# A change to a kernel

A Trainium2 kernel in raw Bass. Each change is traced through the code before it is run; then its result is given, and at the end why.

## The inputs

The reference program's inputs, by name, type and shape:

~~~text
L0_attn_x: float32 [16, 256, 128]
L0_attn_W_qkv: float32 [128, 384]
L0_attn_ln_gamma: float32 [8]
L0_attn_ln_beta: float32 [8]
L0_attn_W_proj: float32 [128, 128]
L0_attn_b_proj: float32 [128]
L0_ffn_Wqkv: float32 [6, 128, 3072]
L0_ffn_q_scale: float32 [6, 64]
L0_ffn_k_scale: float32 [6, 64]
L0_ffn_Wo: float32 [6, 1024, 128]
L0_ffn_ln_g: float32 [6, 128]
L0_ffn_ln_b: float32 [6, 128]
L0_ffn_W1: float32 [6, 128, 682]
L0_ffn_b1: float32 [6, 682]
L0_ffn_W2: float32 [6, 341, 128]
L0_ffn_b2: float32 [6, 128]
~~~

## The kernel

This version passes the check below. Parts that the changes do not touch are left out, as marked.

~~~python
import numpy as np
import concourse.bass as bass
from concourse import mybir
from contextlib import ExitStack
F32 = mybir.dt.float32
F32R = mybir.dt.float32r
I32 = mybir.dt.int32
ALU = mybir.AluOpType
ACT = mybir.ActivationFunctionType
AX = mybir.AxisListType
P = 128
SEQS, LEN, DM = 16, 256, 128
TOKENS = SEQS * LEN
BLOCKS = LEN // P
TILES = TOKENS // P
W1N, H1, DH1 = 64, 16, 8
DEPTH, HEADS, DH, WIN = 6, 16, 64, 32
INNER = HEADS * DH
PAIRS = HEADS // 2
UNIT = 512
KEYS = 2 * WIN
RING = 4
NBLOCKS = SEQS * BLOCKS
NORMS = 2 * HEADS + BLOCKS
QK_SCALE = 8.0
LN_EPS = 1e-5
HID = int(DM * 4 * 2 / 3)
HTILE = [(0, 128), (128, 128), (256, HID - 256)]
DRAIN = 12
NEG = 3.0e38
LN_IN_SCALE = 65536.0
HALF_LOG = 5.545177444479562
def consts():
# ... lines 34 to 48 left out
    seen = (i % WIN <= j) & (j <= i % WIN + WIN)
    first = seen & ((i >= 2 * WIN) | (j >= WIN))
    mask = np.where(np.concatenate([first, seen, seen, seen], 1), 0.0, -NEG)
    ident = np.eye(P)
    own_head = (np.arange(P)[:, None] % W1N // DH1 == np.arange(H1 // 2)[None, :])
    small = np.concatenate([mask, ident, own_head], 1).astype(np.float32)
    return rot.reshape(P, -1), small
def build(nc, x_in, w_first, wqkv, wo, qkscale, fw1, fw2, vectors, c_rot, c_small, out):
    ctx = ExitStack()
    with ctx:
        def sb(name, shape, dt=F32):
            return ctx.enter_context(nc.sbuf_tensor(name, shape, dt))
        def sem(name):
            return ctx.enter_context(nc.semaphore(name))
        X1 = sb("X1", [P, TILES, DM])
        x1_kept = nc.dram_tensor("x1_kept", (P, TILES * DM), F32, kind="Internal").ap()
        xT = sb("xT", [P, TOKENS])
        rot = sb("rot", [P, 4, BLOCKS, DH])
        MW = BLOCKS * 2 * KEYS
        small = sb("small", [P, MW + P + H1 // 2])
        mask = small[:, 0:MW]
        ident = small[:, MW:MW + P]
# ... lines 71 to 95 left out
        qT = sb("qT", [P, PAIRS, 4, 2 * WIN])
        flat_x1 = X1[:, :, :].rearrange("p t c -> p (t c)")
        KT = PAIRS * (WIN + LEN)
        kT = flat_x1[:, 0:KT].rearrange("p (a k) -> p a k", a=PAIRS)
        oT = flat_x1[:, KT:KT + INNER].rearrange("p (a q) -> p a q", a=PAIRS)
        hid = flat_x1[:, KT + INNER:KT + INNER + 3 * LEN].rearrange("p (c q) -> p c q", c=3)
        VA = sb("VA", [P, RING, INNER])
        VB = sb("VB", [P, RING, INNER])
# ... lines 104 to 107 left out
        PT = sb("PT", [P, PAIRS, P])
# ... lines 109 to 117 left out
        PA0, PA1, PB, PC = (ctx.enter_context(nc.psum_tensor(f"pair{i}", [P, 1024], F32)) for i in range(4))
        banks = [x[:, k * 512:(k + 1) * 512] for x in (PA0, PA1, PB, PC) for k in range(2)]
        STEP = {
# ... lines 121 to 125 left out
        PER_SEQ = {
# ... lines 127 to 129 left out
        LOADS = ("wq_loaded", "qks_loaded", "wo_loaded", "fw1_loaded", "w2_loaded", "g_loaded", "b1_loaded", "b2_loaded")
        PARTS = ("wq_high", "wq_low_q", "wq_low_k", "wq_low_v", "tabled", "w1_high", "w1_ready")
        ONCE = ("x1_stored", "x1_back", "w_loaded", "c_loaded", "rot_loaded", "x_in0", "x_in1", "x_in2", "x_in3", "w_summed", "w_meant", "w_centred", "v_zeroed", "v_cleared")
        FIRST = {
            "a_stats": 1, "a_aggr": 1, "a_xn": 1, "a_xT_done": 1, "a_xT_kept": 1, "a_qkv_done": 1, "a_squared": 1, "a_v_kept": 2,
            "a_summed": 1, "a_eps": 2, "a_ln": 1, "a_seed": 1, "a_newton": 3, "a_normed": 1, "a_biased": 1, "a_qkn": 1,
            "a_qkT_done": 1, "a_q_kept": 1, "a_k_kept": 1, "a_spread": 1, "a_scored": 1, "a_maxed": 1, "a_shifted": 1,
            "a_exp": 1, "a_pT_done": 1, "a_pT_kept": 1, "a_pv_done": 1, "a_inverse": 1, "a_divided": 1, "a_oT_done": 1,
            "a_oT_kept": 1, "a_y_done": 1, "a_resid": 1, "a_stats2": 1, "a_aggr2": 1, "a_z": 1, "a_zT_done": 1, "a_zT_kept": 1,
        }
        S = {n: sem(n) for n in (*STEP, *PER_SEQ, *LOADS, *PARTS, *ONCE, *FIRST, "xf0", "xf1", "vb0", "vb1", "vb2", "vb3",
                                 "stored", "opened", "o_t", "o_sum", "zeroed", "emptied",
                                 "cleared", "waited")}
        def apart(e):
            e.sem_inc(S["waited"], 1)
        def give_ahead(e):
            e.sem_inc(S["x_done"], SEQS)
# ... lines 147 to 149 left out
        def x1_again(q):
            at = q % X1_RING * LEN
            return wq_raw[:, at:at + LEN].rearrange("p (b c) -> p b c", c=DM)
        def out_rows(q):
            return xT[:, q * LEN:(q + 1) * LEN].rearrange("p (b c) -> p b c", c=DM)
# ... lines 155 to 162 left out
        def bc(ap, n, inner):
            return ap.rearrange("p (n o) -> p n o", o=1).broadcast_to([P, n, inner])
        def rep(ap, n, inner):
            return ap.rearrange("p (o d) -> p o d", o=1).broadcast_to([P, n, inner])
        def h3(ap, d):
            return ap.rearrange("p (n d) -> p n d", d=d)
        V_ = nc.vector
        T_ = nc.tensor
        A_ = nc.scalar
        G_ = nc.gpsimd
        def mm(out, lhsT, rhs, start=True, stop=True, **k):
            return T_.matmul(out, lhsT, rhs, start=start, stop=stop, **k)
        def tr(out, in_, idn=None):
            return T_.transpose(out, in_, ident if idn is None else idn)
        HALF1 = H1 // 2
        WIDE1 = H1 * W1N
        NV = DH1 + 1
        NN = 2 * H1 + 2
        V_RING = 6
# ... lines 182 to 185 left out
        qT1 = own[:, 8 * P:10 * P].rearrange("p (r c) -> p r c", r=2)
        z1 = own[:, 10 * P:12 * P].rearrange("p (r c) -> p r c", r=2)
        sq1, kT1, o1, oT1 = own[:, 12 * P:14 * P], own[:, 14 * P:15 * P], own[:, 15 * P:16 * P], own[:, 16 * P:17 * P]
        wc = flat(ts[:, :, :])[:, 0:2 * P]
        w_mean = flat(ts[:, :, :])[:, 2 * P:2 * P + 2 * H1]
        v1 = flat(VA[:, :, :])[:, 0:V_RING * 2 * H1 * NV].rearrange("p (r w c) -> p r w c", r=V_RING, w=2)
        kx1 = flat(sq[:, :, :]).rearrange("p (r c) -> p r c", r=2)
        sx1 = Sx[:, :, :, :, :].rearrange("p r a w k -> p r (a w k)")
        pT1 = flat(PT[:, :, :])
        st = flat(f_tok[:, :, :, :])
        ss1, var1, ln1, y1, nt1 = st[:, 0:2 * H1], st[:, 40:40 + NN], st[:, 80:80 + NN], st[:, 120:120 + NN], st[:, 160:160 + NN]
        rn1 = st[:, 200:280].rearrange("p (r c) -> p r c", r=2)
        mv1 = st[:, 280:288].rearrange("p (r k c) -> p r k c", r=2, k=2)
        st6, st6b = st[:, 288:294], st[:, 296:302]
        mx1, rden1 = st[:, 304:304 + H1], st[:, 320:320 + H1]
        B_S, B_PT, B_IN, B_OUT = PB, PA1, banks[6], banks[7]
        xnT_b, qkT_b, zT_b = B_IN[:, 0:P], B_IN[:, P:3 * P], B_IN[:, 3 * P:4 * P]
        o_b = B_OUT[:, 0:H1 * NV].rearrange("p (n d) -> p n d", d=NV)
        oT_b, y_b = B_OUT[:, 2 * P:3 * P], B_OUT[:, 3 * P:4 * P]
        def qkv_b(i):
            return banks[i % 2]
        def nth(name, i, k=None):
            return FIRST[name] * i + (FIRST[name] if k is None else k)
        def tile(i):
            return 0 <= i < TILES
        def norm(s):
            return 0 <= s < TILES + 8
        LAST = TILES - 1
        def first_stage(e, step, begin, end):
            for s in range(begin, end):
                step(e, s)
        def prepare(dve):
            V_.memset(st[:, 0:336], 1.0)
            V_.memset(v1[:, :, :, :], 0.0).then_inc(S["v_zeroed"], 1)
            dve.wait_ge(S["v_zeroed"], 1)
            ones = v1[:, :, :, :].rearrange("p r w (n d) -> p r w n d", d=2 * NV)
            for r in range(V_RING):
                V_.memset(ones[0:W1N, r, :, :, DH1], 1.0)
                last = V_.memset(ones[W1N:P, r, :, :, NV + DH1], 1.0)
            last.then_inc(S["v_cleared"], 1)
            dve.wait_ge(S["w_loaded"], 16)
            V_.tensor_reduce(w_mean, h3(w_qkv[:, 0:2 * P], DH1), axis=AX.X, op=ALU.add).then_inc(S["w_summed"], 1)
            dve.wait_ge(S["w_summed"], 1)
            V_.tensor_scalar(w_mean, w_mean, 1.0 / DH1, None, ALU.mult).then_inc(S["w_meant"], 1)
            dve.wait_ge(S["w_meant"], 1)
            V_.tensor_tensor(h3(wc, DH1), h3(w_qkv[:, 0:2 * P], DH1), bc(w_mean, 2 * H1, DH1), ALU.subtract).then_inc(S["w_centred"], 1)
            dve.wait_ge(S["v_cleared"], 1)
        def first_dve(e, s):
            i = s - 7
            if tile(i):
                e.wait_ge(S["a_biased"], nth("a_biased", i))
                e.wait_ge(S["a_y_done"], nth("a_y_done", i))
                if tile(i + 1):
                    e.wait_ge(S["a_pv_done"], nth("a_pv_done", i + 1))
                V_.tensor_tensor(X1[:, i, :], y_b, X1[:, i, :], ALU.add).then_inc(S["a_resid"], 1)
            if norm(s - 1):
                e.wait_ge(S["a_eps"], nth("a_eps", s - 1))
            i = s - 2
            if tile(i):
                e.wait_ge(S["a_squared"], nth("a_squared", i))
                V_.tensor_reduce(ss1, h3(sq1, DH1), axis=AX.X, op=ALU.add).then_inc(S["a_summed"], 1)
            i = s - 7
            if tile(i):
                e.wait_ge(S["a_resid"], nth("a_resid", i))
                if tile(i - 1):
                    e.wait_ge(S["a_aggr2"], nth("a_aggr2", i - 1))
                V_.bn_stats(st6b, X1[:, i, :]).then_inc(S["a_stats2"], 1)
                e.wait_ge(S["a_stats2"], nth("a_stats2", i))
                if tile(i - 2):
                    e.wait_ge(S["a_z"], nth("a_z", i - 2))
                V_.bn_aggr(mv1[:, (s + 1) % 2, 1, :], st6b).then_inc(S["a_aggr2"], 1)
            i = s - 4
            if tile(i):
                e.wait_ge(S["a_scored"], nth("a_scored", i))
                if tile(i - 1):
                    e.wait_ge(S["a_shifted"], nth("a_shifted", i - 1))
                V_.tensor_reduce(mx1, h3(B_S[:, :], W1N), axis=AX.X, op=ALU.max).then_inc(S["a_maxed"], 1)
            i = s - 6
            if tile(i):
                e.wait_ge(S["a_pv_done"], nth("a_pv_done", i))
                if tile(i - 1):
                    e.wait_ge(S["a_divided"], nth("a_divided", i - 1))
                V_.reciprocal(rden1, o_b[:, :, DH1]).then_inc(S["a_inverse"], 1)
                e.wait_ge(S["a_inverse"], nth("a_inverse", i))
                if tile(i - 1):
                    e.wait_ge(S["a_oT_done"], nth("a_oT_done", i - 1))
                V_.tensor_tensor(h3(o1, DH1), o_b[:, :, 0:DH1], bc(rden1, H1, DH1), ALU.mult).then_inc(S["a_divided"], 1)
            i = s - 4
            if tile(i):
                e.wait_ge(S["a_maxed"], nth("a_maxed", i))
                if tile(i - 2):
                    e.wait_ge(S["a_pT_done"], nth("a_pT_done", i - 2))
                V_.tensor_tensor(h3(sx1[:, i % 2, :], W1N), h3(B_S[:, :], W1N), bc(mx1, H1, W1N),
                                 ALU.subtract).then_inc(S["a_shifted"], 1)
            i = s + 1
            if tile(i):
                if i % 8 == 0:
                    e.wait_ge(S[f"x_in{i // 8}"], 16)
                if tile(i - 1):
                    e.wait_ge(S["a_aggr"], nth("a_aggr", i - 1))
                V_.bn_stats(st6, X1[:, i, :]).then_inc(S["a_stats"], 1)
                e.wait_ge(S["a_stats"], nth("a_stats", i))
                if tile(i - 2):
                    e.wait_ge(S["a_xn"], nth("a_xn", i - 2))
                V_.bn_aggr(mv1[:, i % 2, 0, :], st6).then_inc(S["a_aggr"], 1)
            if norm(s):
                e.wait_ge(S["a_normed"], nth("a_normed", s))
            i = s
            if tile(i):
                if tile(i - 2):
                    e.wait_ge(S["a_xT_done"], nth("a_xT_done", i - 2))
                V_.tensor_scalar(xn[:, i % 2, :], X1[:, i, :], mv1[:, s % 2, 0, 0:1], rn1[:, s % 2, 2 * H1:2 * H1 + 1],
                                 ALU.subtract, ALU.mult).then_inc(S["a_xn"], 1)
            i = s - 2
            if tile(i):
                e.wait_ge(S["a_v_kept"], nth("a_v_kept", i))
                if tile(i - 2):
                    e.wait_ge(S["a_qkT_done"], nth("a_qkT_done", i - 2))
                V_.tensor_tensor(h3(qkn[:, i % 2, :], DH1), h3(qkv_b(i)[:, 0:2 * P], DH1), bc(rn1[:, s % 2, 0:2 * H1], 2 * H1, DH1),
                                 ALU.mult).then_inc(S["a_qkn"], 1)
            i = s - 8
            if tile(i):
                if tile(i - 2):
                    e.wait_ge(S["a_zT_done"], nth("a_zT_done", i - 2))
                V_.tensor_scalar(z1[:, i % 2, :], X1[:, i, :], mv1[:, s % 2, 1, 0:1], rn1[:, s % 2, 2 * H1 + 1:2 * H1 + 2],
                                 ALU.subtract, ALU.mult).then_inc(S["a_z"], 1)
        def first_pool(e, s):
            if norm(s):
                if tile(s - 2):
                    e.wait_ge(S["a_summed"], nth("a_summed", s - 2))
                if tile(s):
                    e.wait_ge(S["a_aggr"], nth("a_aggr", s))
                if tile(s - 8):
                    e.wait_ge(S["a_aggr2"], nth("a_aggr2", s - 8))
                if norm(s - 1):
                    e.wait_ge(S["a_normed"], nth("a_normed", s - 1))
                G_.tensor_scalar(var1[:, 0:2 * H1], ss1, LN_EPS, None, ALU.add).then_inc(S["a_eps"], 1)
                G_.tensor_scalar(var1[:, 2 * H1:NN], mv1[:, s % 2, :, 1], LN_EPS, None, ALU.add).then_inc(S["a_eps"], 1)
            i = s - 1
            if tile(i):
                e.wait_ge(S["a_xn"], nth("a_xn", i))
                G_.tensor_tensor(X1[:, i, :], X1[:, i, :], bias_out, ALU.add).then_inc(S["a_biased"], 1)
            if norm(s):
                e.wait_ge(S["a_seed"], nth("a_seed", s))
                G_.tensor_tensor(nt1, var1, y1, ALU.mult).then_inc(S["a_newton"], 1)
                e.wait_ge(S["a_newton"], nth("a_newton", s, 1))
                G_.tensor_tensor(nt1, nt1, y1, ALU.mult).then_inc(S["a_newton"], 1)
                e.wait_ge(S["a_newton"], nth("a_newton", s, 2))
                G_.tensor_scalar(nt1, nt1, -0.5, 1.5, ALU.mult, ALU.add).then_inc(S["a_newton"], 1)
                e.wait_ge(S["a_newton"], nth("a_newton", s, 3))
                if tile(s - 2):
                    e.wait_ge(S["a_xn"], nth("a_xn", s - 2))
                if tile(s - 4):
                    e.wait_ge(S["a_qkn"], nth("a_qkn", s - 4))
                if tile(s - 10):
                    e.wait_ge(S["a_z"], nth("a_z", s - 10))
                G_.tensor_tensor(rn1[:, s % 2, 0:NN], nt1, y1, ALU.mult).then_inc(S["a_normed"], 1)
            i = s - 3
            if tile(i):
                e.wait_ge(S["a_k_kept"], nth("a_k_kept", i))
                if tile(i - 2):
                    e.wait_ge(S["a_scored"], nth("a_scored", i - 2))
                for w in range(2):
                    last = G_.tensor_tensor(h3(kx1[:, i % 2, w * UNIT:(w + 1) * UNIT], W1N),
                                            rep(kT1[:, w * W1N:(w + 1) * W1N], HALF1, W1N), bc(own_head, HALF1, W1N), ALU.mult)
                last.then_inc(S["a_spread"], 1)
            if s in (4, 10, 16):
                for half in range(2):
                    rest_of_projection(e, Place(e, 0).at(0), 0, s // 6, half)
            if s == 8:
                e.wait_ge(S["rot_loaded"], 16)
                for i in range(2):
                    tables(e, Place(e, 0).at(0), 0, i)
        def first_act(e, s):
            i = s - 1
            if tile(i):
                e.wait_ge(S["a_xT_done"], nth("a_xT_done", i))
                if tile(i - 2):
                    e.wait_ge(S["a_qkv_done"], nth("a_qkv_done", i - 2))
                A_.activation(xnT[:, i % 2, :], xnT_b, ACT.Copy).then_inc(S["a_xT_kept"], 1)
            if norm(s):
                e.wait_ge(S["a_eps"], nth("a_eps", s))
                if norm(s - 1):
                    e.wait_ge(S["a_seed"], nth("a_seed", s - 1))
                A_.activation(ln1, var1, ACT.Ln, scale=LN_IN_SCALE).then_inc(S["a_ln"], 1)
                e.wait_ge(S["a_ln"], nth("a_ln", s))
                if norm(s - 1):
                    e.wait_ge(S["a_normed"], nth("a_normed", s - 1))
                A_.activation(y1, ln1, ACT.Exp, scale=-0.5, bias=vec_half[:, 0:1]).then_inc(S["a_seed"], 1)
            i = s - 5
            if tile(i):
                e.wait_ge(S["a_pT_done"], nth("a_pT_done", i))
                if tile(i - 1):
                    e.wait_ge(S["a_pv_done"], nth("a_pv_done", i - 1))
                A_.activation(pT1, B_PT[:, :], ACT.Copy).then_inc(S["a_pT_kept"], 1)
            i = s - 3
            if tile(i):
                e.wait_ge(S["a_qkT_done"], nth("a_qkT_done", i))
                if tile(i - 1):
                    e.wait_ge(S["a_spread"], nth("a_spread", i - 1))
                A_.activation(kT1, qkT_b[:, P:2 * P], ACT.Identity, scale=gamma, bias=beta).then_inc(S["a_k_kept"], 1)
                if tile(i - 2):
                    e.wait_ge(S["a_scored"], nth("a_scored", i - 2))
                A_.activation(qT1[:, i % 2, :], qkT_b[:, 0:P], ACT.Identity, scale=gamma, bias=beta).then_inc(S["a_q_kept"], 1)
            i = s - 6
            if tile(i):
                e.wait_ge(S["a_oT_done"], nth("a_oT_done", i))
                if tile(i - 1):
                    e.wait_ge(S["a_y_done"], nth("a_y_done", i - 1))
                A_.activation(oT1, oT_b, ACT.Copy).then_inc(S["a_oT_kept"], 1)
            i = s - 4
            if tile(i):
                e.wait_ge(S["a_shifted"], nth("a_shifted", i))
                A_.activation(sx1[:, i % 2, :], sx1[:, i % 2, :], ACT.Exp).then_inc(S["a_exp"], 1)
            i = s - 1
            if tile(i):
                e.wait_ge(S["a_qkv_done"], nth("a_qkv_done", i))
                if tile(i - 1):
                    e.wait_ge(S["a_summed"], nth("a_summed", i - 1))
                A_.activation(sq1, qkv_b(i)[:, 0:2 * P], ACT.Square, scale=float(DH1) ** -0.5).then_inc(S["a_squared"], 1)
                if tile(i - V_RING):
                    e.wait_ge(S["a_pv_done"], nth("a_pv_done", i - V_RING))
                for odd in range(2):
                    rows = slice(odd * W1N, (odd + 1) * W1N)
                    new = qkv_b(i)[rows, 2 * P:4 * P].rearrange("p (w n h d) -> p w n h d", w=2, h=2, d=DH1)[:, :, :, odd, :]
                    to = v1[rows, i % V_RING, :, :].rearrange("p w (n h d) -> p w n h d", h=2, d=NV)[:, :, :, odd, 0:DH1]
                    A_.activation(to, new, ACT.Copy).then_inc(S["a_v_kept"], 1)
            i = s - 9
            if tile(i):
                e.wait_ge(S["a_zT_done"], nth("a_zT_done", i))
                A_.activation(xT[:, i * P:(i + 1) * P], zT_b, ACT.Copy).then_inc(S["a_zT_kept"], 1)
            if s in (3, 9, 15):
                e.wait_ge(S["wq_loaded"], 16 * (s // 6 + 1))
                round_projection(0, s // 6)
        def first_pe(e, s):
            i = s - 4
            if tile(i):
                e.wait_ge(S["a_spread"], nth("a_spread", i))
                e.wait_ge(S["a_q_kept"], nth("a_q_kept", i))
                if tile(i - 1):
                    e.wait_ge(S["a_shifted"], nth("a_shifted", i - 1))
                for w in range(2):
                    for half in range(2):
                        rows = slice(half * W1N, (half + 1) * W1N)
                        last = mm(B_S[w * W1N:(w + 1) * W1N, half * UNIT:(half + 1) * UNIT], qT1[rows, i % 2, w * W1N:(w + 1) * W1N],
                                  kx1[rows, i % 2, w * UNIT:(w + 1) * UNIT])
                last.then_inc(S["a_scored"], 1)
            i = s - 1
            if tile(i):
                e.wait_ge(S["a_xn"], nth("a_xn", i))
                if tile(s - 10):
                    e.wait_ge(S["a_zT_kept"], nth("a_zT_kept", s - 10))
                if tile(s - 4):
                    e.wait_ge(S["a_q_kept"], nth("a_q_kept", s - 4))
                tr(xnT_b, xn[:, i % 2, :]).then_inc(S["a_xT_done"], 1)
            i = s - 5
            if tile(i):
                e.wait_ge(S["a_exp"], nth("a_exp", i))
                if tile(i - 1):
                    e.wait_ge(S["a_pT_kept"], nth("a_pT_kept", i - 1))
                for a in range(HALF1):
                    last = tr(B_PT[:, a * P:(a + 1) * P], sx1[:, i % 2, a * P:(a + 1) * P])
# ... lines 448 to 479 left out
            if tile(i):
                e.wait_ge(S["a_z"], nth("a_z", i))
                if tile(s - 3):
                    e.wait_ge(S["a_q_kept"], nth("a_q_kept", s - 3))
                elif tile(i - 1):
                    e.wait_ge(S["a_zT_kept"], nth("a_zT_kept", i - 1))
                tr(zT_b, z1[:, i % 2, :]).then_inc(S["a_zT_done"], 1)
            i = s - 6
            if tile(i):
# ... lines 489 to 504 left out
            def __init__(self, e, turn, last=False):
                self.e, self.turn, self.last, self.known = e, turn, last, {}
            def at(self, t):
                self.t = t
                return self
            def times(self, n):
                if isinstance(self.turn, int):
                    return self.turn * n
                if n not in self.known:
                    self.known[n] = self.e.snap(self.turn * n)
                return self.known[n]
            def has(self, back):
                return 0 <= self.t - back and not (self.last and self.t - back >= NBLOCKS)
            def seq(self, ago):
                q, rest = divmod(self.t - ago, BLOCKS)
                return None if rest or q < 0 or (self.last and q >= SEQS) else q
            def norms(self, back):
                return 0 <= self.t - back and not (self.last and self.t - back > NBLOCKS + 4)
            def columns(self, back):
                at = (self.t - back) % NBLOCKS * P
                return slice(at, at + P)
        def tokens(q):
            at = q % SEQS * LEN
            return slice(at, at + LEN)
        def blocks(pl, name, back, k):
            per = STEP[name]
            return pl.times(NBLOCKS * per) + ((pl.t - back) * per + k)
        def seqs(pl, name, q, k):
            per = PER_SEQ[name]
            return pl.times(SEQS * per) + (q * per + k)
        def layers(pl, per, ahead, k):
            return pl.times(per) + (ahead * per + k)
        def shifted_rows(pl, back):
            per = 16 * (2 if (pl.t - back) % BLOCKS else 1)
            return pl.times(NBLOCKS // RING * per) + ((pl.t - back) // RING + 1) * per
        def steps(e, step):
            pl = Place(e, 0)
            for t in range(1, DRAIN):
                step(e, pl.at(t))
            for turn in range(DEPTH):
                pl = Place(e, turn, turn == DEPTH - 1)
                for t in range(DRAIN, DRAIN + NBLOCKS):
                    step(e, pl.at(t))
        def project(layer, pair, high, low, first):
            w_high, w_low = wq_high[layer % 2], wq_low[layer % 2]
            for u in range(2):
                cols = slice(first + u * UNIT, first + (u + 1) * UNIT)
                out = pair[:, u * UNIT:(u + 1) * UNIT]
                mm(out, high, w_high[:, cols], True, False)
                mm(out, low, w_high[:, cols], False, False)
                last = mm(out, high, w_low[:, cols], False, True)
            return last
        def begin_pe(e, k):
            if k == 0:
                e.wait_ge(S["emptied"], 2)
                e.wait_ge(S["a_qkn"], nth("a_qkn", LAST))
                e.wait_ge(S["a_v_kept"], nth("a_v_kept", LAST))
                e.wait_ge(S["xs_ready"], 2)
            elif k == 1:
                e.wait_ge(S["a_pT_kept"], nth("a_pT_kept", LAST))
            else:
                e.wait_ge(S["rotated"], 1)
# ... lines 567 to 570 left out
        def projections(t):
            return (PA0, PA1) if t % 2 == 0 else (PA1, PA0)
        SLOT = BLOCKS * P
        def feed_banks(t):
            other = projections(t)[1]
            return other[:, 0:UNIT], other[:, UNIT:2 * UNIT], PC[:, UNIT:2 * UNIT]
        def step_pe(e, pl):
# ... lines 578 to 617 left out
            if pl.has(1):
# ... lines 619 to 621 left out
                elif t == 1:
                    e.wait_ge(S["a_zT_kept"], nth("a_zT_kept", LAST))
                    e.wait_ge(S["a_resid"], nth("a_resid", LAST))
                for a in range(PAIRS):
                    last = tr(PC[:, a * P:(a + 1) * P], qk[:, then, 0, a * P:(a + 1) * P])
# ... lines 627 to 751 left out
        def begin_act(e, part):
            one, other = projections(0)
            if part == 0:
                e.wait_ge(S["a_scored"], nth("a_scored", LAST))
                e.wait_ge(S["q_done"], 1)
                A_.activation(sq[:, 0, :], one[:, :], ACT.Square).then_inc(S["squared"], 1)
# ... lines 758 to 760 left out
            else:
                e.wait_ge(S["v_done"], 1)
                e.wait_ge(S["a_pv_done"], nth("a_pv_done", LAST))
                A_.activation(VA[:, 0, :], one[:, :], ACT.Copy).then_inc(S["v_kept"], 1)
        def seed(e, pl):
            e.wait_ge(S["guarded"], blocks(pl, "guarded", 0, 1))
            if pl.norms(1):
                e.wait_ge(S["normed"], blocks(pl, "normed", 1, 1))
            A_.activation(rnt[:, :], ss[:, :], ACT.Ln, scale=LN_IN_SCALE).then_inc(S["ln_done"], 1)
            e.wait_ge(S["ln_done"], blocks(pl, "ln_done", 0, 1))
            A_.activation(rn0[:, :], rnt[:, :], ACT.Exp, scale=-0.5, bias=vec_half[:, 0:1]).then_inc(S["seeded"], 1)
# ... lines 772 to 867 left out
        LOADED_AT = (12, 19, 25)
        ROUNDED_AT = (15, 21, 27)
        LOW_AT = (16, 18, 22, 24, 28, 30)
        TABLES_AT = (14, 20)
        def round_projection(layer, k):
            part = slice(k * INNER, (k + 1) * INNER)
            A_.activation(wq_high[layer % 2][:, part], wq_raw[:, :], ACT.Copy).then_inc(S["wq_high"], 1)
        def round_x(e, pl, q):
            e.wait_ge(S["x_done"], seqs(pl, "x_done", q, 1))
            at = q % SEQS * LEN
            A_.activation(xs_h[0:64, q % 2, :], xT[0:64, at:at + LEN], ACT.Copy).then_inc(S["xs_hi"], 1)
            A_.activation(xs_h[64:P, q % 2, 1:LEN], xT[64:P, at:at + LEN - 1], ACT.Copy).then_inc(S["xs_hi"], 1)
        def rest_of_x(e, pl, q):
            e.wait_ge(S["xs_hi"], seqs(pl, "xs_hi", q, 2))
            at = q % SEQS * LEN
            G_.tensor_tensor(xs_l[0:64, q % 2, :], xT[0:64, at:at + LEN], xs_h[0:64, q % 2, :].bitcast(F32),
                             ALU.subtract).then_inc(S["xs_ready"], 1)
            G_.tensor_tensor(xs_l[64:P, q % 2, 1:LEN], xT[64:P, at:at + LEN - 1],
                             xs_h[64:P, q % 2, 1:LEN].bitcast(F32), ALU.subtract).then_inc(S["xs_ready"], 1)
        def tables(e, pl, ahead, i):
            e.wait_ge(S["qks_loaded"], layers(pl, 16, ahead, 16))
            to = tab[:, (pl.turn + ahead) % 2, :, :, :]
            swapped = (qks[:, i, :].rearrange("p (o a c) -> p o a c", o=1, a=2)[:, :, ::-1, :]
                       .broadcast_to([P, BLOCKS, 2, DH // 2]))
            G_.tensor_tensor(to[:, 2 * i, :, :], rot[:, 2 * i, :, :], rep(qks[:, i, :], BLOCKS, DH),
                             ALU.mult).then_inc(S["tabled"], 1)
            G_.tensor_tensor(to[:, 2 * i + 1, :, :].rearrange("p b (a c) -> p b a c", a=2),
                             rot[:, 2 * i + 1, :, :].rearrange("p b (a c) -> p b a c", a=2), swapped,
                             ALU.mult).then_inc(S["tabled"], 1)
        def rest_of_projection(e, pl, ahead, k, half):
            layer = pl.turn + ahead
            part = slice(k * INNER + half * UNIT, k * INNER + (half + 1) * UNIT)
            e.wait_ge(S["wq_high"], layers(pl, 3, ahead, k + 1))
            G_.tensor_tensor(wq_low[layer % 2][:, part], wq_raw[:, half * UNIT:(half + 1) * UNIT], wq_high[layer % 2][:, part].bitcast(F32),
                             ALU.subtract).then_inc(S["wq_low_" + "qkv"[k]], 1)
        def rotate(pl, kind, source):
            now, b, halves = pl.t % 2, pl.t % BLOCKS, dict(a=2, c=DH // 2)
            factors = tab[:, (pl.turn + pl.t // NBLOCKS) % 2, :, :, :]
            V_.tensor_tensor(h3(qk[:, now, kind, :], DH), h3(source[:, :], DH), rep(factors[:, 2 * kind, b, :], HEADS, DH), ALU.mult)
            swapped = source[:, :].rearrange("p (h a c) -> p h a c", **halves)[:, :, ::-1, :]
            sines = (factors[:, 2 * kind + 1, b, :].rearrange("p (o a c) -> p o a c", o=1, a=2)
                     .broadcast_to([P, HEADS, 2, DH // 2]))
            V_.tensor_tensor(ts[:, kind, :].rearrange("p (h a c) -> p h a c", **halves), swapped, sines,
                             ALU.mult).then_inc(S["rotated"], 1)
        def square_sums(kind):
            V_.tensor_reduce(ss[:, kind * HEADS:(kind + 1) * HEADS], h3(sq[:, kind, :], DH), axis=AX.X,
                             op=ALU.add).then_inc(S["summed"], 1)
        def begin_dve(e, kind):
            if kind == 0:
                e.wait_ge(S["emptied"], 2)
                e.wait_ge(S["tabled"], 4)
                e.wait_ge(S["a_qkv_done"], nth("a_qkv_done", LAST))
            e.wait_ge(S["squared"], kind + 1)
            rotate(Place(e, 0).at(0), kind, projections(0)[kind])
            square_sums(kind)
        def step_dve(e, pl):
# ... lines 924 to 926 left out
            def write_mask(back):
                if not pl.has(back):
                    return
                if pl.has(back + 2):
                    e.wait_ge(S["o_kept"], blocks(pl, "o_kept", back + 2, 1))
                elif not pl.has(back + 1):
                    e.wait_ge(S["opened"], 1)
                else:
                    e.wait_ge(S["shifted"], blocks(pl, "shifted", back + 1, 1))
                bb = (t - back) % BLOCKS
                V_.tensor_copy(h3(PB[:, :], P), rep(mask[:, bb * P:(bb + 1) * P], PAIRS, P)).then_inc(S["masked"], 1)
            def update_x():
                if pl.has(4):
                    e.wait_ge(S["y_done"], blocks(pl, "y_done", 4, 1))
                    V_.tensor_tensor(xT[:, pl.columns(4)], PC[:, 0:P], xT[:, pl.columns(4)], ALU.add).then_inc(S["x_updated"], 1)
# ... lines 942 to 946 left out
            if pl.has(2):
# ... lines 948 to 950 left out
                V_.tensor_tensor(Sx[:, now, :, :, :].rearrange("p a w k -> p (a w) k"), h3(PB[:, :], KEYS),
                                 bc(mx[:, now, :], HEADS, KEYS), ALU.subtract).then_inc(S["shifted"], 1)
            if b == 1:
                update_x()
# ... lines 955 to 993 left out
            if q is not None:
# ... lines 995 to 1009 left out
                for h in range(BLOCKS):
                    last = V_.tensor_scalar(f_tok[:, q % 2, h, :], bank2[:, h * P:(h + 1) * P], f_mv[:, h, 0:1], None,
                                            ALU.subtract)
                last.then_inc(S["centred"], 1)
            q = pl.seq(10)
            if q is not None:
                for c, (lo, size) in enumerate(HTILE):
                    e.wait_ge(S["gelu_done"], seqs(pl, "gelu_done", q, c + 1))
                    V_.scalar_tensor_tensor(hid[0:size, c, :], (bank0, bank1, bank2)[c][0:size, LEN:2 * LEN],
                                            vec_b1[0:size, c:c + 1], hid[0:size, c, :], ALU.add, ALU.mult).then_inc(S["gated"], 1)
        def step_pool(e, pl):
            t, b, now, then = pl.t, pl.t % BLOCKS, pl.t % 2, (pl.t - 1) % 2
            if pl.has(1):
                e.wait_ge(S["normed"], blocks(pl, "normed", 1, 1))
                for kind in range(2):
                    x = h3(qk[:, then, kind, :], DH)
                    e.wait_ge(S["added"], blocks(pl, "added", 1, kind + 1))
                    G_.tensor_tensor(x, x, bc(rn[:, then, kind * HEADS:(kind + 1) * HEADS], HEADS, DH),
                                     ALU.mult).then_inc(S["scaled"], 1)
            q = pl.seq(10)
            if q is not None:
                if q % SEQS == 0:
                    e.wait_ge(S["w1_high"], layers(pl, 1, q // SEQS, 1))
                    G_.tensor_tensor(w1_l[:, :], w1_raw[:, :], w1_h[:, :].bitcast(F32), ALU.subtract).then_inc(S["w1_ready"], 1)
                e.wait_ge(S["x_kept"], seqs(pl, "x_kept", q, 1))
                if q:
                    e.wait_ge(S["w1_done"], seqs(pl, "w1_done", q - 1, 3))
                G_.tensor_tensor(f_l[:, :], f_x[:, :], f_h[:, :].bitcast(F32), ALU.subtract).then_inc(S["low_done"], 1)
            q = pl.seq(-1)
            if q is not None:
# ... lines 1040 to 1042 left out
            if pl.has(0):
                for kind in range(2):
                    e.wait_ge(S["rotated"], blocks(pl, "rotated", 0, kind + 1))
                    G_.tensor_tensor(qk[:, now, kind, :], qk[:, now, kind, :], ts[:, kind, :], ALU.add).then_inc(S["added"], 1)
                    if kind == 0 and not pl.last and t in LOW_AT:
                        rest_of_projection(e, pl, 1, LOW_AT.index(t) // 2, LOW_AT.index(t) % 2)
                    if kind == 0 and not pl.last and t in TABLES_AT:
                        tables(e, pl, 1, TABLES_AT.index(t))
            if pl.norms(0):
# ... lines 1052 to 1055 left out
                apart(e)
                G_.tensor_scalar(ss[:, :], ss[:, :], 1e-24, None, ALU.max).then_inc(S["guarded"], 1)
            if pl.has(2):
                e.wait_ge(S["inverted"], blocks(pl, "inverted", 2, 1))
                x = Sx[:, now, :, :, :].rearrange("p a w k -> p (a w) k")
                G_.tensor_tensor(x, x, bc(rden[:, now, :], HEADS, KEYS), ALU.mult).then_inc(S["weighed"], 1)
            if pl.norms(0):
                e.wait_ge(S["seeded"], blocks(pl, "seeded", 0, 1))
                G_.tensor_tensor(rnt[:, :], ss[:, :], rn0[:, :], ALU.mult).then_inc(S["newton"], 1)
                e.wait_ge(S["newton"], blocks(pl, "newton", 0, 1))
                G_.tensor_tensor(rnt[:, :], rnt[:, :], rn0[:, :], ALU.mult).then_inc(S["newton"], 1)
                e.wait_ge(S["newton"], blocks(pl, "newton", 0, 2))
                apart(e)
                G_.tensor_scalar(rnt[:, :], rnt[:, :], -0.5, 1.5, ALU.mult, ALU.add).then_inc(S["newton"], 1)
                e.wait_ge(S["newton"], blocks(pl, "newton", 0, 3))
                if pl.has(2):
                    e.wait_ge(S["scaled"], blocks(pl, "scaled", 2, 2))
                if t % 2 == 0 and pl.seq(8) is not None:
                    e.wait_ge(S["xn_done"], seqs(pl, "xn_done", pl.seq(8), 1))
                G_.tensor_tensor(rn[:, now, :], rnt[:, :], rn0[:, :], ALU.mult).then_inc(S["normed"], 1)
        def step_sp(sp, pl):
            t, r, b = pl.t, pl.t % RING, pl.t % BLOCKS
# ... lines 1078 to 1102 left out
                sp.dma_start(wo_sb[:, :, :].rearrange("p a b -> p (a b)"), wo[turn + 1, :, :]).then_inc(S["wo_loaded"], 16)
            if not pl.last and t == NBLOCKS + 8:
                sp.wait_ge(S["x_kept"], seqs(pl, "x_kept", SEQS - 1, 1))
                apart(sp)
                sp.dma_start(vec_g[:, :], vectors[turn + 1, :, 0:2]).then_inc(S["g_loaded"], 16)
            if not pl.last and t == NBLOCKS + 9:
                sp.wait_ge(S["gated"], seqs(pl, "gated", SEQS - 1, 3))
                apart(sp)
                sp.dma_start(vec_b1[:, :], vectors[turn + 1, :, 2:8]).then_inc(S["b1_loaded"], 16)
            if not pl.last and t == NBLOCKS + 10:
                sp.wait_ge(S["x_done"], seqs(pl, "x_done", 2 * SEQS - 1, 1))
                apart(sp)
                sp.dma_start(w2_sb[:, :, :].rearrange("p a b -> p (a b)"), fw2[turn + 1, :, :]).then_inc(S["w2_loaded"], 16)
                sp.dma_start(vec_b2[:, :], vectors[turn + 1, :, 8:10]).then_inc(S["b2_loaded"], 16)
            q = pl.seq(5)
            if q is not None:
                at = q % SEQS * LEN
                sp.wait_ge(S["x_updated"], blocks(pl, "x_updated", 4, 1))
                apart(sp)
                if q > 1:
                    sp.wait_ge(S["turned"], seqs(pl, "turned", q - 2, 1))
                    apart(sp)
                sp.dma_start(xf[0:64, q % 2, :], xT[0:64, at:at + LEN]).then_inc(S[f"xf{q % 2}"], 16)
                sp.dma_start(xf[64:P, q % 2, 1:LEN], xT[64:P, at:at + LEN - 1]).then_inc(S[f"xf{q % 2}"], 16)
            if pl.has(0):
                shift_values(sp, pl)
        def shift_values(sp, pl):
            r, b = pl.t % RING, pl.t % BLOCKS
            done = S[f"vb{r}"]
            sp.wait_ge(S["v_kept"], blocks(pl, "v_kept", 0, 1))
            apart(sp)
            if pl.has(4):
                sp.wait_ge(S["av_done"], blocks(pl, "av_done", 4, 1))
                apart(sp)
            sp.dma_start(VB[WIN:P, r, :], VA[0:P - WIN, r, :]).then_inc(done, 16)
            if b == 1:
                sp.dma_start(VB[0:WIN, r, :], VA[P - WIN:P, r - 1, :]).then_inc(done, 16)
        def empty(e):
            G_.memset(ss[:, :], 1.0)
            G_.memset(qT[:, :, :, :], 0.0).then_inc(S["emptied"], 1)
            e.wait_ge(S["emptied"], 1)
            for x in (xs_h, xs_l):
                G_.memset(x[64:P, :, 0:1].bitcast(F32), 0.0)
            G_.memset(xf[64:P, :, 0:1], 0.0).then_inc(S["emptied"], 1)
        def clear(dve):
            dve.wait_ge(S["a_y_done"], nth("a_y_done", LAST))
            for r in range(0, RING, BLOCKS):
                V_.memset(VB[0:WIN, r, :], 0.0)
            dve.wait_ge(S["x1_stored"], 16 * 4)
            dve.wait_ge(S["a_z"], nth("a_z", LAST))
            V_.memset(kT[:, :, 0:WIN], 0.0).then_inc(S["cleared"], 1)
        @block.sync
        def _(sp):
            tiles_in = x_in.rearrange("(t p) d -> p t d", p=P)
            sp.dma_start(X1[:, 0:8, :], tiles_in[:, 0:8, :]).then_inc(S["x_in0"], 16)
            sp.dma_start(w1_raw[:, 0:w_first.shape[1]], w_first).then_inc(S["w_loaded"], 16)
            sp.dma_start(small[:, :], c_small).then_inc(S["c_loaded"], 16)
            sp.dma_start(X1[:, 8:16, :], tiles_in[:, 8:16, :]).then_inc(S["x_in1"], 16)
            sp.dma_start(X1[:, 16:24, :], tiles_in[:, 16:24, :]).then_inc(S["x_in2"], 16)
            sp.dma_start(X1[:, 24:32, :], tiles_in[:, 24:32, :]).then_inc(S["x_in3"], 16)
            sp.dma_start(rot[:, :, :, :].rearrange("p a b c -> p (a b c)"), c_rot).then_inc(S["rot_loaded"], 16)
            sp.dma_start(wq_raw[:, :], wqkv[0, :, 0:INNER]).then_inc(S["wq_loaded"], 16)
            sp.dma_start(qks[:, :, :].rearrange("p a b -> p (a b)"), qkscale[0, :, :]).then_inc(S["qks_loaded"], 16)
            sp.dma_start(wo_sb[:, :, :].rearrange("p a b -> p (a b)"), wo[0, :, :]).then_inc(S["wo_loaded"], 16)
            sp.dma_start(w2_sb[:, :, :].rearrange("p a b -> p (a b)"), fw2[0, :, :]).then_inc(S["w2_loaded"], 16)
            sp.dma_start(vec_g[:, :], vectors[0, :, 0:2]).then_inc(S["g_loaded"], 16)
            sp.dma_start(vec_b1[:, :], vectors[0, :, 2:8]).then_inc(S["b1_loaded"], 16)
            sp.dma_start(vec_b2[:, :], vectors[0, :, 8:10]).then_inc(S["b2_loaded"], 16)
            for k in range(1, 3):
                sp.wait_ge(S["wq_low_" + "qk"[k - 1]], 2)
                sp.dma_start(wq_raw[:, :], wqkv[0, :, k * INNER:(k + 1) * INNER]).then_inc(S["wq_loaded"], 16)
            for g in range(4):
                sp.wait_ge(S["a_resid"], nth("a_resid", 8 * g + 7))
                sp.dma_start(x1_kept[:, g * 8 * DM:(g + 1) * 8 * DM], flat_x1[:, g * 8 * DM:(g + 1) * 8 * DM]).then_inc(S["x1_stored"], 16)
            shift_values(sp, Place(sp, 0).at(0))
            sp.wait_ge(S["a_zT_done"], nth("a_zT_done", LAST))
            sp.wait_ge(S["cleared"], 1)
            sp.dma_start(w1_raw[:, :], fw1[0, :, :]).then_inc(S["fw1_loaded"], 16)
            steps(sp, step_sp)
            o = out.rearrange("(t p) d -> p t d", p=P)
            for q in range(SEQS):
                sp.wait_ge(S["o_sum"], q + 1)
                sp.dma_start(o[:, q * BLOCKS:(q + 1) * BLOCKS, :], out_rows(q)).then_inc(S["stored"], 16)
            sp.wait_ge(S["stored"], 16 * SEQS)
        @block.gpsimd
        def _(pool):
            give_ahead(pool)
            G_.memset(eps[:, :], LN_EPS)
            G_.memset(vec_half[:, :], HALF_LOG).then_inc(S["zeroed"], 1)
            empty(pool)
            pool.wait_ge(S["emptied"], 2)
            first = Place(pool, 0).at(0)
            pool.wait_ge(S["w_loaded"], 16)
            pool.wait_ge(S["c_loaded"], 16)
            first_stage(pool, first_pool, -1, TILES + 3)
            pool.wait_ge(S["a_spread"], nth("a_spread", LAST))
            rest_of_x(pool, first, 0)
            pool.wait_ge(S["xs_ready"], 2)
            first_stage(pool, first_pool, TILES + 3, TILES + 9)
            step_pool(pool, first)
            steps(pool, step_pool)
        @block.scalar
        def _(act):
            act.wait_ge(S["zeroed"], 1)
            A_.preload_act_table_set("natural_log_exp_and_others")
            first = Place(act, 0).at(0)
            act.wait_ge(S["w_loaded"], 16)
            act.wait_ge(S["v_cleared"], 1)
            first_stage(act, first_act, -1, TILES + 1)
            act.wait_ge(S["emptied"], 2)
            act.wait_ge(S["a_zT_kept"], nth("a_zT_kept", 2 * BLOCKS - 1))
            for q in range(2):
                round_x(act, first, q)
            first_stage(act, first_act, TILES + 1, TILES + 6)
            begin_act(act, 0)
            first_stage(act, first_act, TILES + 6, TILES + 7)
            begin_act(act, 1)
            first_stage(act, first_act, TILES + 7, TILES + 8)
            begin_act(act, 2)
            first_stage(act, first_act, TILES + 8, TILES + 9)
            seed(act, first)
            steps(act, step_act)
        @block.vector
        def _(dve):
            prepare(dve)
            first_stage(dve, first_dve, -1, TILES + 6)
            begin_dve(dve, 0)
            first_stage(dve, first_dve, TILES + 6, TILES + 7)
            begin_dve(dve, 1)
            first_stage(dve, first_dve, TILES + 7, TILES + 9)
            clear(dve)
            steps(dve, step_dve)
        @block.tensor
        def _(pe):
            pe.wait_ge(S["c_loaded"], 16)
            pe.wait_ge(S["w_centred"], 1)
            first_stage(pe, first_pe, -1, TILES + 5)
            begin_pe(pe, 0)
            first_stage(pe, first_pe, TILES + 5, TILES + 6)
            begin_pe(pe, 1)
            first_stage(pe, first_pe, TILES + 6, TILES + 7)
            begin_pe(pe, 2)
            first_stage(pe, first_pe, TILES + 7, TILES + 9)
            steps(pe, step_pe)
def kernel(L0_attn_x, L0_attn_W_qkv, L0_attn_ln_gamma, L0_attn_ln_beta, L0_attn_W_proj, L0_attn_b_proj, L0_ffn_Wqkv,
           L0_ffn_q_scale, L0_ffn_k_scale, L0_ffn_Wo, L0_ffn_ln_g, L0_ffn_ln_b, L0_ffn_W1, L0_ffn_b1, L0_ffn_W2,
           L0_ffn_b2):
    import concourse.bacc as bacc
    from concourse.bass_utils import run_bass_kernel_spmd
    a = lambda x: np.ascontiguousarray(x)
    wide = lambda x: np.broadcast_to(a(x)[None, :], (P, x.shape[0]))
    first = np.concatenate([a(L0_attn_W_qkv), a(L0_attn_W_proj), wide(L0_attn_b_proj),
                            np.tile(a(L0_attn_ln_gamma), H1)[:, None], np.tile(a(L0_attn_ln_beta), H1)[:, None]], 1)
    scales = np.stack([a(L0_ffn_q_scale), a(L0_ffn_k_scale)], 1).reshape(DEPTH, 1, 2 * DH)
    w2 = np.zeros((DEPTH, 3 * P, DM), np.float32)
    w2[:, :HID] = a(L0_ffn_W2)
    vectors = np.zeros((DEPTH, P, 10), np.float32)
    vectors[:, :, 0], vectors[:, :, 1], vectors[:, :, 8] = a(L0_ffn_ln_g), a(L0_ffn_ln_b), a(L0_ffn_b2)
    for k in range(2):
        for j, (lo, size) in enumerate(HTILE):
            vectors[:, :size, 2 + 3 * k + j] = a(L0_ffn_b1)[:, k * HID + lo:k * HID + lo + size]
    c_rot, c_small = consts()
    w = a(L0_ffn_Wqkv)
    arrays = {
        "x_in": a(L0_attn_x).reshape(TOKENS, DM),
        "w_first": first,
        "wqkv": w,
        "wo": a(L0_ffn_Wo).reshape(DEPTH, PAIRS, P, DM).transpose(0, 2, 1, 3).reshape(DEPTH, P, PAIRS * DM),
        "qkscale": np.broadcast_to(scales, (DEPTH, P, 2 * DH)),
        "fw1": a(L0_ffn_W1),
        "fw2": w2.reshape(DEPTH, 3, P, DM).transpose(0, 2, 1, 3).reshape(DEPTH, P, 3 * DM),
        "vectors": vectors,
        "c_rot": c_rot,
        "c_small": c_small,
    }
    arrays = {k: np.ascontiguousarray(v) for k, v in arrays.items()}
    nc = bacc.Bacc("TRN2", target_bir_lowering=False, num_devices=1)
    args = [nc.dram_tensor(k, v.shape, mybir.dt.from_np(v.dtype), kind="ExternalInput").ap() for k, v in arrays.items()]
    out = nc.dram_tensor("out", (TOKENS, DM), F32, kind="ExternalOutput").ap()
    build(nc, *args, out)
    r = run_bass_kernel_spmd(nc, [arrays], core_ids=[0])
    return r.results[0]["out"].reshape(SEQS, LEN, DM)
~~~

## The check

Each version is built for the chip and then run in the instruction-level simulator with its race detector on. The run must end, and the outputs must be finite and agree with the reference within bounds. A version can fail by a data race, a semaphore race, a deadlock, NaN or inf, wrong values, a read of memory that it has not written, or a refusal by the build. The simulator fills memory that was never written with NaN and refuses most reads of bytes that still belong to an earlier tile. The race detector takes semaphore waits and drains, with what follows from them, as order. Queue order serves between TensorE's matmuls and transposes, except in the row-tile case below; on another engine it does not order a compute instruction's write after an earlier compute instruction's read, whatever the distance. It also counts as data races, when nothing orders them, two engines on one PSUM bank and 32-partition quadrant, reads included; two matmuls from different row tiles of one tiling mode into one bank and quadrant; and two Pool instructions in which different Q7 cores both read or both write the same 16 partitions, the cores being counted from each operand's start partition. A wait on an engine's compute instruction covers its earlier compute instructions. Most reads of SBUF or PSUM bytes last written under another tensor's name are refused, padding included.

## Change 1, to the kernel above

~~~diff
--- before.py
+++ after.py
@@ -303,12 +303,6 @@
                     e.wait_ge(S["a_qkT_done"], nth("a_qkT_done", i - 2))
                 V_.tensor_tensor(h3(qkn[:, i % 2, :], DH1), h3(qkv_b(i)[:, 0:2 * P], DH1), bc(rn1[:, s % 2, 0:2 * H1], 2 * H1, DH1),
                                  ALU.mult).then_inc(S["a_qkn"], 1)
-            i = s - 8
-            if tile(i):
-                if tile(i - 2):
-                    e.wait_ge(S["a_zT_done"], nth("a_zT_done", i - 2))
-                V_.tensor_scalar(z1[:, i % 2, :], X1[:, i, :], mv1[:, s % 2, 1, 0:1], rn1[:, s % 2, 2 * H1 + 1:2 * H1 + 2],
-                                 ALU.subtract, ALU.mult).then_inc(S["a_z"], 1)
         def first_pool(e, s):
             if norm(s):
                 if tile(s - 2):
@@ -349,6 +343,13 @@
                     last = G_.tensor_tensor(h3(kx1[:, i % 2, w * UNIT:(w + 1) * UNIT], W1N),
                                             rep(kT1[:, w * W1N:(w + 1) * W1N], HALF1, W1N), bc(own_head, HALF1, W1N), ALU.mult)
                 last.then_inc(S["a_spread"], 1)
+            i = s - 8
+            if tile(i):
+                e.wait_ge(S["a_normed"], nth("a_normed", s))
+                if tile(i - 2):
+                    e.wait_ge(S["a_zT_done"], nth("a_zT_done", i - 2))
+                G_.tensor_scalar(z1[:, i % 2, :], X1[:, i, :], mv1[:, s % 2, 1, 0:1], rn1[:, s % 2, 2 * H1 + 1:2 * H1 + 2],
+                                 ALU.subtract, ALU.mult).then_inc(S["a_z"], 1)
             if s in (4, 10, 16):
                 for half in range(2):
                     rest_of_projection(e, Place(e, 0).at(0), 0, s // 6, half)
@@ -1195,7 +1196,7 @@
             pool.wait_ge(S["w_loaded"], 16)
             pool.wait_ge(S["c_loaded"], 16)
             first_stage(pool, first_pool, -1, TILES + 3)
-            pool.wait_ge(S["a_spread"], nth("a_spread", LAST))
+            pool.wait_ge(S["a_z"], nth("a_z", TILES + 2 - 8))
             rest_of_x(pool, first, 0)
             pool.wait_ge(S["xs_ready"], 2)
             first_stage(pool, first_pool, TILES + 3, TILES + 9)
~~~

### Trace

1. Inventory by hunk.
 - Hunk 1 removes from `first_dve` the z block: tile i = s-8, wait `a_zT_done` i-2, write z1[i%2] from X1[i], mv1[s%2,1,0], rn1[s%2, col 33], increment `a_z`.
 - Hunk 2 adds the block to `first_pool`, after the spread and before `rest_of_projection`, with a new wait `a_normed` nth(s).
 - Hunk 3 changes the Pool wait before `rest_of_x` from `a_spread` LAST to `a_z` nth(TILES+2-8).

2. Is the new operation legal on Pool? All operands are SBUF views starting at partition 0: z1 in `own`, X1, and mv1 and rn1 in `st`. Both pointer scalars are fp32 [P,1]. No PSUM is touched, which the Trainium skill's GPSIMD reference would forbid. Subtract and mult are ordinary fp32 operations. No written rule is broken.

3. Who writes X1[i] before Pool reads it? DVE adds y at s-1 and increments `a_resid`. The explicit `a_resid` wait is absent in Pool. At the head of the same Pool step stands `e.wait_ge(S["a_aggr2"], nth("a_aggr2", s - 8))`; aggr2 follows `a_stats2`, which follows `a_resid`. For s=8, i=0: aggr2 of tile 0 ran at DVE s=7 into mv1[(7+1)%2=0], and Pool reads mv1[8%2=0]. Both X1 and mv1 are ordered.

4. rn1[s%2] is written by Pool in the same step, and Pool program order alone would not do. The added wait `a_normed` nth(s) = s+1 closes it; at s=8 it is 9. z ends at s=39, where norm(39) holds, so the increment exists (40).

5. Overwrites after the read.
 - mv1: DVE aggr2 of tile i+2 waits `a_z` nth(i), now a real cross-engine wait.
 - rn1: Pool at s waits `a_z` of s-10, the last z that read that slot, issued at Pool s-2.
 - z1: the `a_zT_done` i-2 wait moved along; PE waits `a_z` before reading.
 - X1: `clear` waits `a_z` LAST before `V_.memset(kT...)`; `step_pe` at t==1 waits `a_zT_kept` LAST, behind every z.

6. Did anyone use `a_z` as a proxy for earlier DVE work? The printed waiters are PE zT, Pool rn1, DVE aggr2 and `clear`. PE needs z1 and bank 6, whose printed readers are ACT with `a_q_kept`/`a_zT_kept` waits. `clear` runs on DVE and has met `a_stats2` and `a_resid` itself. SP's w1_raw load waits `a_zT_done` LAST; bias_out reads by Pool finish before `a_resid`, which precedes aggr2 and z. The definition of `own` is left out, so its alias is not guessed; the write is still bracketed by `a_zT_done`.

7. Does a cycle appear? Pool z at s waits zT of tile s-10. The PE index line is left out; with ACT reading tile s-9, zT of s-10 is taken to belong to PE step s-1. That needs `a_z` s-10 from Pool s-2 and `a_q_kept` s-4 from ACT s-1. ACT s-1 needs Pool spread and eps of earlier steps. DVE aggr2 at step s waits z of tile s-9, Pool step s-1, whose zT of s-11 belongs to PE s-2. No printed edge there asks for DVE step s.

8. Tail. Pool stops after s=34; z is tile 26, needing zT 24 from PE s=33. PE runs to s=36 before `begin_pe` 0, which needs `xs_ready` 2, so Pool gets there. Pool 39: z 31 needs zT 29, at PE s=38, after `begin_pe(1)`. `begin_pe(2)` needs `rotated` 1 from DVE after s=37; DVE there needs z 28 (Pool 36, zT 26, PE 35). DVE 38 needs z 29, Pool 37, zT 27, PE 36. ACT 38 needs zT 29, whose z is Pool 37. The printed chain descends.

9. Hunk 3. `rest_of_x` has operands starting at partition 64, so different Q7 cores touch partitions that full-width operations served from another core. All earlier Pool work must be complete. At s=34 the order is eps, newton, normed, spread 31, z 26; z is last. `nth("a_z", 26)` = 27 is exactly that z, and covers the spread. With the old wait z would have stayed open. The `xs_ready` 2 wait after guards s=35. `a_z` has Pool as its only incrementer.

10. `rest_of_projection` at s = 10, 16 and `tables` at s=8 follow z at full width from partition 0 (at s = 4 there is no z yet), so core ownership matches; their waits come from ACT and SP, which do not need that step's z.

11. Weighing: no fault found. The riskiest new access is Pool's read of X1[i] and mv1 written by DVE, closed by the `a_aggr2` s-8 wait; next is the core overlap at `rest_of_x`, closed by the changed wait. The residual doubt is the left-out PE lines. The forecast is a pass.

Verdict before the run: it passes the check (chance of passing: 85 in 100).

### Result

The version passed the check. It also gave the right result on a Trainium2 chip.

## Why change 1 passed

A near version failed with a data race:

~~~text
RaceCondition: Serialization hazard (Pool instruction with Q7 core 4 reading SBUF partitions 64-79 then Pool instruction with Q7 core 0 reading SBUF partitions 64-79): the earlier instruction is Pool instruction #355 and engine Pool is only synchronized with Pool instructions through #354 when the current instruction issues; two Q7 cores both reading, or both writing, the same 16 SBUF partitions at the same time can corrupt data and hang the Pool engine (seen on trn2 hardware). Make the Pool engine wait for the earlier instruction's completion before it issues the current one.
Earlier instruction:
[cut]
~~~

From that version to this one:

~~~diff
--- before.py
+++ after.py
@@ -1197,5 +1197,5 @@
             pool.wait_ge(S["c_loaded"], 16)
             first_stage(pool, first_pool, -1, TILES + 3)
-            pool.wait_ge(S["a_spread"], nth("a_spread", LAST))
+            pool.wait_ge(S["a_z"], nth("a_z", TILES + 2 - 8))
             rest_of_x(pool, first, 0)
             pool.wait_ge(S["xs_ready"], 2)
~~~

The place most likely to break is the junction in Pool's program between `first_stage(pool, first_pool, -1, TILES + 3)` and `rest_of_x(pool, first, 0)`. `rest_of_x` has operands that begin at partition 64 (`xT[64:P, ...]`), so core 0 takes partitions 64-79, which core 4 serves in every full-width Pool instruction. The message states the rule: two Q7 cores both reading, or both writing, the same 16 partitions need a completion wait between the instructions.

The move makes z the last Pool instruction of s=34, tile 34-8=26, after the spread of tile 31. `pool.wait_ge(S["a_z"], nth("a_z", TILES + 2 - 8))` waits for 27, exactly that z, and covers the earlier Pool work.

The near version differs only there: it kept the wait on `a_spread` LAST. Its message reports Pool synchronized through #354 while #355 is open, with core 4 then core 0 reading 64-79. #355 is very likely that z; the shown text does not name it.

The z operands stay ordered: `a_aggr2` s-8 follows `a_resid` for X1 and mv1, and the added `a_normed` wait covers rn1.

The trace in hindsight. The forecast was right. Step 9 decided it: it found the core overlap at `rest_of_x`, counted z 26 as the last instruction, and said "With the old wait z would have stayed open", which the near version's run bears out.

Steps 6, 7 and 8 rested partly on left-out lines: the definition of `own` and the PE index line ("is taken to belong to PE step s-1"); the waits of `begin_pe` that step 8 uses are printed. The pass settles in the simulator the doubts about a cycle and about the alias of z1; the chip run gave the right result too.

To carry over. When an instruction is moved onto Pool ahead of one whose operands start at another partition, check that the completion wait between them names the last Pool instruction actually issued, not the one that was last before the move.
